# A change to a kernel

A Trainium2 kernel in Tile. Each change is traced through the code before it is run; then its result is given, and at the end why.

## The inputs

From the reference program:

~~~python
kernel_name = 'mk_gnn_resnorm_d1_gnn_r16_466f2a'
~~~

The reference program's inputs, by name, type and shape:

~~~text
x: float32 [3125, 128]
src: int32 [100000]
dst: int32 [100000]
edge_type_5: int32 [100000]
L0_gnn_W_Q: float32 [5, 8, 128, 16]
L0_gnn_W_K: float32 [5, 8, 128, 16]
L0_gnn_W_V: float32 [5, 8, 128, 16]
L0_gnn_attn_bias: float32 [5, 8]
L0_gnn_out_proj_w: float32 [128, 128]
L0_gnn_out_proj_b: float32 [128]
L0_gnn_ln_gamma: float32 [128]
L0_gnn_ln_beta: float32 [128]
~~~

## The kernel

This version passes the check below. Parts that the changes do not touch are left out, as marked.

~~~python
from contextlib import ExitStack
import concourse.bass as bass
import concourse.tile as tile
from concourse import mybir
from concourse._compat import with_exitstack
from concourse.masks import make_identity
F32 = mybir.dt.float32
BF16 = mybir.dt.bfloat16
I32 = mybir.dt.int32
AF = mybir.ActivationFunctionType
ALU = mybir.AluOpType
AX = mybir.AxisListType
PSUM = bass.MemoryType.PSUM
DRAM = bass.MemoryType.DRAM
P = 128
# ... lines 16 to 18 left out
R = 5
HEADS = 8
HD = 16
H = 128
E = 100000
# ... lines 24 to 29 left out
J = 34
# ... lines 31 to 34 left out
GE = 512
T = GE // P
NGR = -(-E // GE)
HG = 99
HR = NGR - HG
G3 = 3
STEPS = [NGR % G3] + [G3] * (NGR // G3)
NST = len(STEPS)
G0 = [sum(STEPS[:k]) for k in range(NST + 1)]
AT = [(k, i) for k in range(NST) for i in range(STEPS[k])]
WN = 25
WR = WN * R
RH = 3
QN = 8
QR = QN * R
NTILE = -(-E // P)
LANES = R * HEADS
L3 = G3 * LANES
SEG = 64
WIDE = GE + 2 * SEG
MW = WIDE + 1
PADS = GE - SEG - (E - (NGR - 1) * GE) + (2 * HG - NGR) * (GE - SEG)
PW = H + HEADS
FAR = 4000
KVB = 4
# ... lines 60 to 67 stand in the diff
SHUT = -(2.0 ** 126)
@with_exitstack
def gnn_kernel(
    ctx: ExitStack,
    tc: tile.TileContext,
    x: bass.AP,
    src: bass.AP,
    dst: bass.AP,
    edge_type: bass.AP,
    w_q: bass.AP,
    w_k: bass.AP,
    w_v: bass.AP,
    attn_bias: bass.AP,
    out_w: bass.AP,
    out_b: bass.AP,
    gamma: bass.AP,
    beta: bass.AP,
    out: bass.AP,
):
# ... lines 87 to 89 left out
    with tc.manual_schedule():
        windowed_path(
            tc, n_bad_i, x, src, dst, edge_type, w_q, w_k, w_v, attn_bias, out_w, out_b,
# ... lines 93 to 95 left out
    with tc.If(n_bad > 0):
        general_path(
            tc, x, src, dst, edge_type, w_q, w_k, w_v, attn_bias, out_w, out_b, gamma, beta, out
        )
assert G0[-1] == NGR
def slack(b):
    n = min(P * b, N)
    e = E * n / N
    return int(5.0 * max(e * (1 - e / E), 0.0) ** 0.5) + 16 if 0 < n < N else 0
def full_at(b):
    last = P * E // N * (b + 1) + slack(b + 1)
    return -(-min(E, last) // GE) - 1 if b < NT - 1 else NGR - 1
def tiles_of(g):
    return -(-min(GE, E - g * GE) // P)
def block_of(g):
    return min(
        b for b in range(NT)
        if b == NT - 1 or P * E // N * (b + 1) - slack(b + 1) >= min(E, (g + 1) * GE)
    )
def windowed_path(
    tc, n_bad_i, x, src, dst, edge_type, w_q, w_k, w_v, attn_bias, out_w, out_b, gamma, beta, out
):
    nc = tc.nc
    ctx = ExitStack()
    const = ctx.enter_context(tc.tile_pool(name="const", bufs=1))
# ... lines 121 to 123 left out
    key_d = dram.tile([NGR, GE], BF16, name="key_d")
    msk_d = dram.tile([NGR, MW], BF16, name="msk_d")
    def keep(name, shape, dt=F32):
        return const.tile(shape, dt, name=name)
    idx = keep("idx", [P, T, NGR], I32)
    nkey = keep("nkey", [P, T, NGR])
    over = keep("over", [P, NGR, R])
    shut = keep("shut", [P, R, NT0], BF16)
    first = keep("first", [1, NGR], I32)
    first15 = keep("first15", [1, NGR * T], I32)
# ... lines 134 to 140 left out
    wq = keep("wq", [P, R, H])
    wkv = keep("wkv", [P, R, 2, H])
    xg = keep("xg", [P, EARLY, H])
    xi = keep("xi", [P, EARLY], I32)
    nkx = keep("nkx", [P, EARLY])
    def kv_tile(name, n):
        pool = ctx.enter_context(tc.tile_pool(name=f"pool_{name}", bufs=1))
        return pool.tile([P, n * T * G3, KVW], F32, name=name)
    early = kv_tile("kv_early", KVA)
    ahead = ctx.enter_context(tc.tile_pool(name="ahead", bufs=1))
    pre = ExitStack()
    load = pre.enter_context(tc.tile_pool(name="load", bufs=1))
    pps = pre.enter_context(tc.tile_pool(name="pps", bufs=1, space=PSUM))
    work = pre.enter_context(tc.tile_pool(name="work", bufs=2))
# ... lines 155 to 162 stand in the diff
    xn = keep("xn", [P, NT, H])
    nc.vector.memset(xn[:, NT - 1, :], 0.0)
    fr = load.tile([1, NGR * T], I32, name="fr")
    nc.vector.memset(fr[:, NTILE:], 0)
# ... lines 167 to 178 stand in the diff
        )
    def load_weights(queue, t, a):
        rows = a.rearrange("r k h d -> (r k) (h d)")
        for p0, p1 in ((0, 32), (32, R * HEADS)):
            queue.dma_start(t[p0:p1, :], rows[p0:p1])
    load_weights(nc.scalar, wn[: R * HEADS, :], w_k)
    load_weights(nc.sync, wn[R * HEADS :, :], w_v)
    load_x(0, 2)
    load_x(2, 4, nc.scalar)
    def load_rows(name, a, pad):
        t = load.tile([HG, 2, GE], I32, name=name)
        nc.vector.memset(t[:, 1, :], pad)
        nc.sync.dma_start(t[:, 0, :], a[: HG * GE].rearrange("(g i) -> g i", i=GE))
        nc.sync.dma_start(
# ... lines 193 to 199 stand in the diff
    mid = SEG + 1
    dst_w = load.tile([HG, 2, mid + GE + SEG], I32, name="dst_w")
    nc.vector.memset(dst_w[:, 1, :], FAR)
    nc.vector.memset(dst_w[:, 0, :mid], -1)
    def rows_of(first, n):
        return bass.AP(
            tensor=dst.tensor, offset=dst.offset + first * GE - mid, ap=[[GE, n], [1, mid + GE + SEG]]
# ... lines 207 to 217 stand in the diff
    dst_r = dst_w[:, :, mid : mid + GE]
    load_x(4, 8)
# ... lines 220 to 239 stand in the diff
        nc.gpsimd.iota(
            t, pattern=pattern, base=base, channel_multiplier=mult,
            allow_small_or_imprecise_dtypes=True,
        )
        return t
    row_of = iota("row_of", [[0, 1]], 1, mult=1)
    wide_at = iota("wide_at", [[1, R * P]], R * P)
    row_at = wide_at[:, :P]
    five = iota("five", [[R, WN]], WN, mult=-1, pool=load)
    relf = iota("relf", [[1, R]], R, pool=load)
    nrel = iota("nrel", [[-1, R]], R, pool=load)
    lane = iota("lane", [[LANES, G3], [HEADS, R], [1, HEADS]], L3, mult=-1, pool=load)
    eps_t = keep("eps_t", [P, 1])
# ... lines 253 to 258 left out
    lo = load.tile([1, NGR], F32, name="lo")
    hi = load.tile([1, NGR], F32, name="hi")
    def lowest(i):
        if i == 0:
            nc.vector.memset(lo, 0.0)
        for b in range(i, NT - 1, 4):
            a, e = (full_at(b + j) + 1 if b + j < NT - 1 else NGR for j in range(2))
            if a < e:
                nc.vector.memset(lo[:, a:e], float(P * (b + 1)))
    def highest(i):
        for b in range(i, NT, 4):
            mine = [g for g in range(NGR) if block_of(g) == b]
            if mine:
                nc.vector.memset(hi[:, mine[0] : mine[-1] + 1], float(P * (b + 1) - 1))
# ... lines 273 to 293 stand in the diff
        xT = work.tile([P, P], F32, name="xT", bufs=6)
        (nc.vector.tensor_copy if b == 0 else nc.scalar.copy)(xT, tp)
        return xT
    xT = {b: turn(b) for b in range(2)}
    kv_to = wkv.rearrange("h r s (k d) -> h s r k d", d=HD)
    q_to = wq.rearrange("h r (k d) -> h r k d", d=HD)
    for n, d0 in enumerate(range(0, HD, 4)):
        wp = pps.tile([P, 4, 2, R, HEADS], F32, name="wp", tag="pr", bufs=4)
        for d in range(4):
            nc.tensor.transpose(
                wp[:, d].rearrange("h s r k -> h (s r k)"), wn[:, d0 + d :: HD],
                ident[: 2 * R * HEADS, : 2 * R * HEADS],
            )
        for s in range(2):
            (nc.scalar.copy if n % 2 else nc.vector.tensor_copy)(
                kv_to[:, s, :, :, d0 : d0 + 4], wp[:, :, s].rearrange("h d r k -> h r k d")
            )
    held = {}
# ... lines 312 to 314 left out
    def query_weights(d0):
        wnq = held["wnq"]
        wp = pps.tile([P, 8, R, HEADS], F32, name="wpq", tag="wp", bufs=2)
        for d in range(8):
            nc.tensor.transpose(
                wp[:, d].rearrange("h r k -> h (r k)"), wnq[:, d0 + d :: HD],
                ident[: R * HEADS, : R * HEADS],
            )
        nc.scalar.copy(q_to[:, :, :, d0 : d0 + 8], wp.rearrange("h d r k -> h r k d"))
    frf = load.tile([1, NGR], F32, name="frf")
    gap = load.tile([P, NGR], F32, name="gap")
    def begins():
        nc.vector.tensor_copy(frf, fr[:, ::T])
        nc.vector.tensor_copy(first, fr[:, ::T])
        nc.vector.tensor_scalar_mul(first15, fr, float(R * 3))
        fp = pps.tile([P, NGR], F32, name="fp", tag="tr", bufs=2)
        nc.tensor.matmul(fp, ones[0:1, :], frf, start=True, stop=True)
        firsts = load.tile([P, NGR], F32, name="firsts")
        nc.vector.tensor_copy(firsts, fp)
        nc.vector.memset(gap[:, 0:1], 0.0)
        nc.vector.tensor_tensor(
            gap[:, 1:], firsts[:, 1:], firsts[:, : NGR - 1], op=ALU.subtract
        )
    def spills():
        nc.vector.scalar_tensor_tensor(
            gap[:, 1:], gap[:, 1:], float(R), nkey[:, T - 1, : NGR - 1],
            op0=ALU.mult, op1=ALU.add,
        )
        nc.vector.tensor_tensor(
            over,
            gap[:, :, None].to_broadcast([P, NGR, R]),
            nrel[:, None, :].to_broadcast([P, NGR, R]),
            op=ALU.is_equal,
# ... lines 348 to 353 left out
    def weights_b():
        for i in range(G3):
# ... lines 356 to 361 left out
    def project_weights():
        nc.vector.tensor_scalar(floor, floor, -4.0, NEG4, op0=ALU.mult, op1=ALU.add)
        nc.vector.tensor_tensor(lift, lift, beta_t[0:1, :], op=ALU.subtract)
        op_ = pps.tile([P, P], F32, name="op_", tag="tr", bufs=2)
        nc.tensor.transpose(op_, ow, ident)
        nc.scalar.copy(out_wT, op_)
    row_in = keep("row_in", [P, 1])
    gather_heads = keep("gather_heads", [P, G3, HEADS])
    def lanes():
        third = load.tile([P, 2], I32, name="third")
        nc.vector.tensor_scalar_mul(third[:, 0:1], row_of, 171.0)
        nc.vector.tensor_scalar(
            third[:, 1:2], third[:, 0:1], 9, None, op0=ALU.arith_shift_right
        )
        nc.vector.tensor_copy(row_in, third[:, 1:2])
        nc.vector.tensor_scalar(rsum, five, 0.0, None, op0=ALU.is_le)
        nc.vector.scalar_tensor_tensor(
            rsum, five, -float(R), rsum, op0=ALU.is_gt, op1=ALU.mult
        )
        nc.vector.tensor_scalar(lane, lane, 0.0, None, op0=ALU.is_equal)
        nc.vector.tensor_reduce(
            gather_heads, lane.rearrange("p (i r k) -> p i k r", r=R, k=HEADS), AX.X, ALU.add
# ... lines 384 to 390 stand in the diff
            pr = pps.tile([P, 4, H], F32, name="pr", tag="pr", bufs=4)
            nc.tensor.matmul(
                pr[:, : c1 - c0, :], xT, wf[:, c0:c1, :], start=True, stop=True
            )
            if n != 1:
                nc.scalar.copy(kvs[:, c0:c1, :], pr[:, : c1 - c0, :])
            else:
                nc.vector.tensor_copy(kvs[:, c0:c1, :], pr[:, : c1 - c0, :])
            done = (c0, c1) if b == NT - 1 else (0, c1)
            if b == NT - 1 or c1 == 2 * R:
                nc.sync.dma_start(
                    rows[:, done[0] * H : done[1] * H],
                    kvs[:n_, done[0] : done[1]].rearrange("p s h -> p (s h)"),
                )
    kvrow = load.tile([HG, 2, GE], F32, name="kvrow")
    keyr = load.tile([HG, 2, GE], F32, name="keyr")
    near = load.tile([HG, 2, T], F32, name="near")
    typr = load.tile([HG, 2, GE], F32, name="typr")
    def keys_a():
# ... lines 410 to 412 left out
        for s in range(2):
            nc.vector.tensor_scalar(
                keyr[:, s, :], dst_r[:, s, :], basef[:, s : s + 1], float(R),
                op0=ALU.subtract, op1=ALU.mult,
# ... lines 417 to 422 left out
    def keys_b():
        nc.vector.tensor_tensor(keyr, keyr, typ_r, op=ALU.add)
        keyb = load.tile([HG, 2, GE], BF16, name="keyb")
        nc.vector.tensor_tensor(
# ... lines 427 to 429 left out
            op=ALU.subtract,
        )
        to_rows(key_d, keyb)
    def keys_c():
        nc.vector.scalar_tensor_tensor(
            kvrow.rearrange("g s i -> g (s i)"), src_r.rearrange("g s i -> g (s i)"), float(R),
            typ_r.rearrange("g s i -> g (s i)"), op0=ALU.mult, op1=ALU.add,
# ... lines 437 to 447 left out
    def along(a, s, put):
        ep = pps.tile([P, T, HG], F32, name="ep", tag="wp", bufs=2)
        for t in range(T):
            nc.tensor.transpose(ep[:, t, :], a[:, s, t * P : (t + 1) * P], ident[:HG, :HG])
# ... lines 452 to 457 left out
    def turn_types(s):
        ep = pps.tile([P, HG, T], F32, name="et", tag="wp", bufs=2)
        for t in range(T):
            nc.tensor.transpose(ep[:, :, t], typr[:, s, t * P : (t + 1) * P], ident[:HG, :HG])
        return ep
    def put_typ(ep, s, r):
        n = HR if s else HG
        nc.vector.tensor_scalar(
            shut[:, r, s * HG * T : (s * HG + n) * T],
            ep[:, :n].rearrange("p g t -> p (g t)"), float(r), SHUT,
            op0=ALU.not_equal, op1=ALU.mult,
        )
    srt = load.tile([HG, 2, GE], BF16, name="srt")
    def sorted_rows():
        nc.vector.tensor_tensor(
            srt[:, :, : GE - 1], dst_r[:, :, : GE - 1], dst_r[:, :, 1:], op=ALU.is_gt
        )
    def count_rows():
        nc.vector.tensor_reduce(vio[:HG, 0:1], srt[:, :, : GE - 1], AX.XY, ALU.add)
    def short_rows():
        nc.vector.tensor_tensor(
            srt[:, :, : GE - SEG], dst_r[:, :, : GE - SEG], dst_r[:, :, SEG:], op=ALU.is_equal
        )
    def count_short():
        nc.vector.tensor_reduce(vio[:HG, 1:2], srt[:, :, : GE - SEG], AX.XY, ALU.add)
    lrf = load.tile([1, 2, NGR], F32, name="lrf")
    def wide_ends():
        nc.vector.tensor_copy(lrf[:, 0, :], lr)
        nc.vector.tensor_tensor(lrf[:, 1, :], lrf[:, 0, :], frf, op=ALU.subtract)
        nc.vector.tensor_scalar(
            lrf[:, 1, :], lrf[:, 1, :], float(WN - 1), None, op0=ALU.is_gt, op1=ALU.add,
# ... lines 489 to 494 left out
    def sorted_ends():
        counted(3, lrf[:, 0, : NGR - 1], frf[:, 1:], ALU.is_gt)
# ... lines 497 to 500 left out
    def short_tiles():
        spans = load.tile([HG, 2, T], F32, name="spans")
        nc.vector.tensor_tensor(
            spans, dst_r[:, :, P - 1 :: P], dst_r[:, :, ::P], op=ALU.subtract
        )
        nc.vector.tensor_scalar(
            spans, spans, float(QN - 1), None, op0=ALU.is_gt, op1=ALU.add,
# ... lines 508 to 510 left out
        nc.vector.tensor_tensor(
            last, lr[:, NGR - 1 :], fr[:, NTILE - 1 : NTILE], op=ALU.subtract
        )
        nc.vector.tensor_scalar(
            vio[0:1, 7:8], last, float(QN - 1), None, op0=ALU.is_gt
        )
    def checks():
        vp = pps.tile([P, 8], F32, name="vp", tag="tr", bufs=2)
        nc.tensor.matmul(vp, ones, vio, start=True, stop=True)
        nc.vector.tensor_reduce(vio[:, 0:1], vp, AX.X, ALU.add)
        nc.vector.tensor_scalar_add(n_bad_i, vio[0:1, 0:1], -float(PADS + 1))
    typ_ep = {}
    def types(s, rs):
        def run():
            if s not in typ_ep:
                typ_ep[s] = turn_types(s)
            for r in rs:
                put_typ(typ_ep[s], s, r)
        return run
    def late_x():
# ... lines 531 to 537 stand in the diff
        4: [late_x, lambda: highest(0), lambda: highest(1)],
        5: [lanes],
        6: [weights_b, lambda: highest(2), lambda: highest(3)],
        7: [keys_a],
        8: [keys_c],
        9: [lambda: along(kvrow, 0, put_idx)],
        10: [lambda: along(kvrow, 1, put_idx), begins],
        11: [keys_b],
        12: [sorted_rows, short_tiles],
        13: [masks_a],
        14: [masks_b, wide_ends],
        15: [count_rows, sorted_ends],
        16: [short_rows, early_ends],
        17: [count_short, late_ends],
        18: [types(0, (0, 1)), load_query_weights],
        19: [types(0, (2, 3)), types(0, (4,))],
        20: [lambda: fetch_keys(0)],
        21: [lambda: fetch_keys(1)],
    }
    def store_rows(b, q3):
        nc.sync.dma_start(
            q_d[b * P * R * 3 : (b + 1) * P * R * 3, :].rearrange("(p c) h -> p (c h)", c=3 * R),
            q3.rearrange("p r s h -> p (r s h)"),
        )
    first_q = 4
    live = {}
    def groups(k):
        return range(G0[k], G0[k + 1]) if 0 <= k < NST else ()
    def starts(table, a, b, engine):
        _, at = nc.values_load_multi_w_load_instructions(
            table[0:1, a:b],
            engines=[engine],
            min_val=0,
            max_val=(N - 1) * (R * 3 if table is first15 else 1),
            skip_runtime_bounds_check_because="destinations are nodes",
        )
        return at
# ... lines 575 to 581 stand in the diff
        live["qw", k] = qw = ahead.tile([3 * QR, TB, H], BF16, name="qw", bufs=3)
        for a in range(B0[k], B0[k + 1], T):
            b = min(a + T, B0[k + 1])
            for j, f in enumerate(starts(first15, a, b, SPE)):
                nc.sync.dma_start(qw[:, a + j - B0[k], :], q_d[bass.ds(f, 3 * QR), :])
    made = {}
    def turned_q(b):
        tp = pps.tile([P, P], F32, name="tp", tag="tr", bufs=2)
# ... lines 590 to 596 stand in the diff
        nc.tensor.matmul(pr[:, :n_], made["xt", b], wq[:, c0:c1, :], start=True, stop=True)
        made["pr", b, c0] = pr[:, :n_]
        nc.scalar.copy(made["q3", b][:, c0:c1, 0, :], pr[:, :n_])
    def parts_q(b, c0, c1):
        pr, q3 = made["pr", b, c0], made["q3", b][:, c0:c1]
        nc.vector.tensor_tensor(pr, pr, q3[:, :, 0, :], op=ALU.subtract)
        nc.scalar.copy(q3[:, :, 1, :], pr)
        nc.vector.tensor_tensor(q3[:, :, 2, :], pr, q3[:, :, 1, :], op=ALU.subtract)
    for b in range(NT):
        if b + 2 < NT:
            xT[b + 2] = turn(b + 2)
        table(b, xT.pop(b))
        for f in side.get(b, ()):
            f()
# ... lines 611 to 615 left out
    for n, (b, c0, c1) in enumerate(halves):
# ... lines 617 to 619 left out
        for h in halves[max(n - 1, 0) : n] + (halves[-1:] if n == len(halves) - 1 else []):
            parts_q(*h)
            if h[1]:
                store_rows(h[0], made["q3", h[0]])
# ... lines 624 to 631 left out
    late = kv_tile("kv_late", KVB - KVA)
    mid = ps.tile([P, 4 * P], F32, name="mid")
    flow = ctx.enter_context(tc.tile_pool(name="flow", bufs=2))
    def place(k):
        at = k % KVB
        return (early, at * T * G3) if at < KVA else (late, (at - KVA) * T * G3)
    def runs(a, b):
        out_ = []
        for q in range(a, b):
            k = AT[q // T][0]
            kv, at = place(k)
            at += q - T * G0[k]
            if out_ and out_[-1][0] is kv and out_[-1][2] == at:
                out_[-1][2] += 1
# ... lines 646 to 652 stand in the diff
                continue
            ((kv, at, _),) = runs(q, q + 1)
            nc.gpsimd.indirect_dma_start(
                out=kv[:, at, :], out_offset=None, in_=kv_d[:, :],
                in_offset=bass.IndirectOffsetOnAxis(
                    ap=idx[:, q % T, q // T : q // T + 1], axis=0
                ),
            )
    def turn_q(b):
        tp = mid[:, 3 * P :]
        nc.tensor.transpose(tp, xn[:, b, :], ident)
        live["tp", b] = tp
    def turned(b):
        live["xT", b] = xT = flow.tile([P, P], F32, name="xTq", bufs=1)
        nc.scalar.copy(xT, live.pop(("tp", b)))
    def queries(b, c0, c1):
        if c0 == 0:
            live["q3", b] = flow.tile([P, R, 3, H], BF16, name="q3", bufs=2)
        pr = ps.tile([P, c1 - c0, H], F32, name="prq", tag="fin")
        nc.tensor.matmul(pr, live["xT", b], wq[:, c0:c1, :], start=True, stop=True)
        live["pr", b, c0] = pr, live["q3", b][:, c0:c1], c1 - c0
    def first_part(b, c0):
        pr, q3, n = live["pr", b, c0]
        nc.scalar.copy(q3[:, :, 0, :], pr)
    def remainder(b, c0):
        pr, q3, n = live.pop(("pr", b, c0))
        nc.vector.tensor_tensor(pr, pr, q3[:, :, 0, :], op=ALU.subtract)
        live["rem", b, c0] = pr, q3
    def second_part(b, c0):
        rem, q3 = live["rem", b, c0]
        nc.scalar.copy(q3[:, :, 1, :], rem)
    def third_part(b, c0):
        rem, q3 = live.pop(("rem", b, c0))
        nc.vector.tensor_tensor(q3[:, :, 2, :], rem, q3[:, :, 1, :], op=ALU.subtract)
    def store_q(b):
        live.pop(("xT", b))
        store_rows(b, live.pop(("q3", b)))
    def fetch_masks(k):
        n = len(groups(k))
        live["mk", k] = mk = flow.tile([L3, MW], BF16, name="mk", bufs=3)
        rows = msk_d[G0[k] : G0[k] + n]
        nc.sync.dma_start(
            mk[: n * LANES, :],
            bass.AP(tensor=rows.tensor, offset=rows.offset, ap=[[MW, n], [0, LANES], [1, MW]]),
# ... lines 697 to 703 stand in the diff
        live["hot", k] = hot
    def spread_q(k):
        hot, qw = live.pop(("hot", k)), live.pop(("qw", k))
        n = B0[k + 1] - B0[k]
        live["qe", k] = qe = ps.tile([P, T * G3, H], F32, name="qe")
        dest = [qe[:, j, :] for j in range(min(n, T * G3))]
        if k == 0:
            live["qe0"] = qe0 = ps.tile([P, H], F32, name="qe0", tag="fin")
            dest = [qe0] + dest
        for j in range(n):
            nc.tensor.matmul(
                dest[j], hot[:, j * P : (j + 1) * P], qw[:, j, :], start=True, stop=True
            )
    def heads(a):
        return a.rearrange("p g (k d) -> p g k d", d=HD)
    def products(k):
        a, b = B0[k], B0[k + 1]
        qe = live.pop(("qe", k))
        if k == 0:
            ((kv, c0, c1),) = runs(0, 1)
            nc.vector.tensor_tensor(
                kv[:, c0, :H], kv[:, c0, :H], live.pop("qe0"), op=ALU.mult
# ... lines 726 to 728 left out
        for kv, c0, c1 in runs(a, b):
            m = n + c1 - c0
            nc.vector.tensor_tensor(
                kv[:, c0:c1, :H], kv[:, c0:c1, :H], qe[:, n:m], op=ALU.mult
            )
            n = m
    def lanes_of(k):
        if ("lx", k) not in live:
            live["lx", k] = flow.tile([P, T * (G3 + 1), R, HEADS], F32, name="lx", bufs=2)
# ... lines 738 to 750 left out
    def logits(k):
        n = len(groups(k))
        lx = lanes_of(k)
        live["lt", k] = ps.tile([P, T * GE // 2], F32, name="lt")
        into = lx.rearrange("p (u j) r k -> p j u r k", u=T)
        a, m = max(B0[k], 1), B0[k + 1] - max(B0[k], 1)
        if k == 0:
            l0 = flow.tile([P, T * G3, HEADS], F32, name="lg", bufs=1)[:, :1]
# ... lines 759 to 761 left out
            nc.vector.memset(lx[P - SEG :, (T - 2) * (G3 + 1)], 0.0)
        lg = flow.tile([P, T * G3, HEADS], F32, name="lg", bufs=1)[:, :m]
        n = 0
        for kv, c0, c1 in runs(a, B0[k + 1]):
# ... lines 766 to 770 left out
    def closed_lanes(k):
        n, lg, lx = len(groups(k)), live.pop(("lg", k)), live["lx", k]
        into = lx.rearrange("p (u j) r k -> p j u r k", u=T)
        a, m = max(B0[k], 1), lg.shape[1]
        if m == T * n:
            closed(into[:, 1 : n + 1], lg, a)
        else:
            closed(into[:, 1:n], lg[:, : T * (n - 1)], a)
            closed(into[:, n : n + 1, : T - 1], lg[:, T * (n - 1) :], a + T * (n - 1))
            nc.vector.memset(lx[:SEG, (T - 1) * (G3 + 1) + n], 0.0)
    def pass_on(k):
        n = len(groups(k))
        if k + 1 < NST:
# ... lines 784 to 790 left out
    def turned_lanes(k, c, p, w, t, j):
        n = len(groups(k))
        j += (t + T - 1) % T * (G3 + 1)
        nc.tensor.transpose(
            live["lt", k][: n * LANES, c : c + w],
            live["lx", k][p : p + w, j : j + n].rearrange("p g r k -> p (g r k)"),
            ident[p : p + w, p : p + w],
        )
    def turn_logits(k):
# ... lines 800 to 802 left out
        turned_lanes(k, 2 * SEG + GE, 0, SEG, 0, 1)
    def keep_logits(k):
        n = len(groups(k)) * LANES
        ls = flow.tile([L3, GE], F32, name="ls", bufs=2)
        nc.scalar.copy(ls[:n], live["lt", k][:n, 2 * SEG : 2 * SEG + GE])
        live["ls", k] = ls
    def early_places(k):
        e = early_at[k]
        live["diag"] = at = flow.tile([P, R * P], F32, name="diag", bufs=1)
        nc.scalar.activation(at, wide_at, AF.Abs, bias=nkx[:, e : e + 1], scale=1.0)
        nc.scalar.activation(at, at, AF.Relu, bias=1.0, scale=-1.0)
    def early_turn(k, lt):
        e, at = early_at[k], live.pop("diag")
        for c0, c1 in ((0, GE), (GE, R * P)):
            nc.tensor.matmul(lt[:, c0:c1], xg[:, e, :], at[:, c0:c1], start=True, stop=True)
        live["xr"] = flow.tile([P, R * P], F32, name="xr", bufs=1)
    def early_turned(lt):
        nc.scalar.copy(live["xr"], lt[:, : R * P])
    def early_rows(k):
        xr = live.pop("xr")
# ... lines 823 to 828 left out
    def early_keep(k):
        ((kv, c0, _),) = runs(B0[k + 1] - 1, B0[k + 1])
        nc.scalar.copy(kv[:, c0, :], live.pop("rows"))
    def scans(k):
        n = len(groups(k)) * LANES
        mk, lt = live.pop(("mk", k)), live["lt", k][:n, SEG : SEG + WIDE]
# ... lines 835 to 840 left out
    def less_max(k):
        n = len(groups(k)) * LANES
        lt, ls = live.pop(("lt", k)), live["ls", k]
        nc.vector.scalar_tensor_tensor(
            ls[:n], lt[:n, 2 * SEG : 2 * SEG + GE], floor[:n], ls[:n],
            op0=ALU.max, op1=ALU.subtract,
# ... lines 847 to 851 left out
    def turn_exps(k):
        n = len(groups(k))
        ls = live.pop(("ls", k))
# ... lines 855 to 862 left out
    def weights(k):
        n = T * len(groups(k))
        live["wv", k] = wv = flow.tile([P, T * G3, PW], F32, name="wv")
        nc.scalar.copy(wv[:, :n, H:], live["ex", k])
    def weigh(k, g0=0, g1=None):
        a, b = T * g0, T * (len(groups(k)) if g1 is None else g1)
        wv, ex = live["wv", k], live["ex", k]
        kv, at = place(k)
        nc.vector.tensor_tensor(
            heads(wv[:, a:b, :H]), heads(kv[:, at + a : at + b, H:]),
            ex[:, a:b, :, None].to_broadcast([P, b - a, HEADS, HD]), op=ALU.mult,
        )
    def places(g):
        k, i = AT[g]
        if k == NST - 1:
            at = end_slot()[:, i * T * WR :][:, : T * WR].rearrange("p (t w) -> p t w", t=T)
        else:
            at = flow.tile([P, T, WR], F32, name="at", bufs=5)
        n = tiles_of(g)
        for t in range(n):
            nc.scalar.activation(
                at[:, t, :], row_at[:, :WR], AF.Abs, bias=nkey[:, t, g : g + 1], scale=1.0
            )
        nc.scalar.activation(at[:, :n], at[:, :n], AF.Relu, bias=1.0, scale=-1.0)
        live["at", g] = at
    def sums(g):
        k, i = AT[g]
        pp = total(k)[:, i]
        at, wv = live.pop(("at", g)), live["wv", k]
        end = tiles_of(g) - 1
        for t in range(end + 1):
# ... lines 894 to 900 left out
            nc.tensor.matmul(
                pp[:WR], at[:, t, :], wv[:, T * i + t, :], start=(t == 0), stop=(t == end)
            )
        if i == 0:
            live.pop(("wv", k - 1), None)
    def both(k):
        if ("both", k) not in live:
            live["both", k] = ps.tile([P, G3 * (PW + HEADS + WN)], F32, name="both")
        return live["both", k]
    def total(k):
        return both(k)[:, : G3 * PW].rearrange("p (g c) -> p g c", g=G3)
    def norm(k):
        n, pp = len(groups(k)), total(k)
        tot = live["both", k][:, G3 * PW : G3 * (PW + HEADS)].rearrange("p (g c) -> p g c", g=G3)[:WR, :n]
# ... lines 915 to 921 stand in the diff
            den[:, :, :, None].to_broadcast([WR, n, HEADS, HD]),
            op=ALU.mult,
        )
        live["o5", k] = o5
        live.pop(("both", k))
    def relations(k, room=None):
        o5 = live.pop(("o5", k))
        if room is None:
            room = both(k + 1)[:, G3 * (PW + HEADS) :]
        live["nodes", k] = nodes = room[:, : G3 * WN].rearrange("p (g w) -> p g w", g=G3)
        for i, g in enumerate(groups(k)):
            nc.tensor.matmul(nodes[:, i], o5[:, i], rsum[:WR], start=True, stop=True)
    def by_node(k):
        for i, f in enumerate(starts(first, G0[k], G0[k + 1], ACTE)):
            nc.scalar.copy(oT[:, bass.ds(f, WN)], live["nodes", k][:, i])
    def end_slot():
        kv, at = place(NST - 4)
        return kv.rearrange("p n c -> p (n c)")[:, at * KVW : (at + T * G3) * KVW]
# ... lines 940 to 955 left out
    def pair():
        return flow.tile([P, 2, nc.vector.BN_AGGR_DIM], F32, name="mv", bufs=4)
    def moments(mv, h, n):
        stats = flow.tile([P, nc.vector.BN_STATS_DIM], F32, name="stats")
# ... lines 960 to 968 left out
    def residual(b):
# ... lines 970 to 973 left out
        h = flow.tile([P, H], F32, name="h", bufs=2)
        nc.vector.tensor_tensor(h[:n], live.pop(("pj", b))[:n], xb[:n], op=ALU.add)
        moments(live["mv", b][:, 0, :], h[:n], n)
        live["h", b] = h
    def roots(b, c0=0, c1=2):
        sd = flow.tile([P, 2], F32, name="sd")
# ... lines 980 to 983 left out
    def norms(b):
        sd, c0, c1 = live.pop(("sd", b))
        mv = live["mv", b]
        nc.vector.reciprocal(sd[:, c0:c1], sd[:, c0:c1])
        if b < NT and c0 == 0:
            n = min(P, N - b * P)
            h = live.pop(("h", b))
            nc.vector.scalar_tensor_tensor(
                h[:n], h[:n], mv[:n, 0, 0:1], gamma_t[:n], op0=ALU.subtract, op1=ALU.mult
            )
            y = flow.tile([P, H], F32, name="y")
            nc.vector.scalar_tensor_tensor(
                y[:n], h[:n], sd[:n, 0:1], xn[:n, b, :], op0=ALU.mult, op1=ALU.add
# ... lines 997 to 1003 left out
        if b and c1 == 2:
            n = min(P, N - (b - 1) * P)
            z = flow.tile([P, H], F32, name="z")
            nc.vector.tensor_scalar(
                z[:n], live.pop(("y", b - 1))[:n], mv[:n, 1, 0:1], sd[:n, 1:2],
                op0=ALU.subtract, op1=ALU.mult,
            )
            live["z", b - 1] = z
    def store_z(b):
        n = min(P, N - b * P)
        z = live.pop(("z", b))
# ... lines 1015 to 1020 left out
        done_at[b] = max(done_at[b], done_at[b - 1] + 1)
    begun = max(b for b in range(NT) if done_at[b] < NST)
    block_at = {k: b for b, k in done_at.items() if b < begun}
    q_from = {}
    for b in range(first_q, NT):
        q = T * min(g for g in range(NGR) if min(block_of(g) + 1, NT - 1) >= b)
        q_from[b] = max(k for k in range(NST) if B0[k] <= q) - 6
    for b in range(NT - 2, first_q - 1, -1):
        q_from[b] = min(q_from[b], q_from[b + 1] - 2)
    assert q_from[first_q] >= 0
    q_at = {k: b for b, k in q_from.items()}
    for k in range(AHEAD):
        gather(k)
    fetch_rows(0)
    fetch_rows(1)
    fetch_masks(0)
    fetch_masks(1)
    spot(0)
    spread_q(0)
    spot(1)
    fetch_keys(2)
    fetch_rows(2)
    def take(k):
        if k + 3 < NST:
            fetch_keys(k + 3)
            fetch_rows(k + 3)
        if k + 2 < NST:
            fetch_masks(k + 2)
    def half(k):
        if k - 1 in q_at:
            return q_at[k - 1], 0, RH
        return (q_at[k - 2], RH, R) if k - 2 in q_at else (None, 0, 0)
    for k in range(NST):
        new, old = k >= 1, k >= 2
        q0, (q, c0, c1), (q1, d0, _) = q_at.get(k), half(k), half(k - 1)
        done, rooted = block_at.get(k), block_at.get(k - 1)
        place_g, sum_g = list(groups(k - 1)), list(groups(k - 1))
        def place_next():
            if place_g:
                places(place_g.pop(0))
        def sum_next():
            if sum_g:
                sums(sum_g.pop(0))
        soon, near = k + 2 in early_at, k + 1 in early_at
# ... lines 1065 to 1071 left out
        if k == NST - 2:
            places(G0[k + 1])
        elif k == NST - 1:
            place_next()
            place_g.append(G0[k] + 1)
        products(k)
        if k + 1 < NST:
# ... lines 1079 to 1095 left out
        if k + AHEAD < NST:
# ... lines 1097 to 1101 left out
        if k == NST - 1:
# ... lines 1103 to 1117 left out
        if k < NST - 1:
            place_next()
        if k == NST - 1:
            places(G0[k] + 2)
        if k + 2 < NST:
            spot(k + 2)
# ... lines 1124 to 1126 left out
        if k == NST - 1:
# ... lines 1128 to 1145 left out
        if k < NST - 1:
# ... lines 1147 to 1150 left out
    k = NST - 1
    rest = [begun, begun + 1, begun + 2]
    g = list(groups(k))
    assert rest[-1] == NT - 1 and done_at[begun - 1] < k - 1 and done_at[begun] < k
    assert full_at(rest[1]) < G0[k] and len(g) == G3
    room = ps.tile([P, T * G3, H], F32, name="qe").rearrange("p n h -> p (n h)")
    fin = ps.tile([P, RH * H], F32, name="prq", tag="fin")
    live["both", k] = room[:, : G3 * (PW + HEADS + WN)]
    weights(k)
    roots(begun)
    for i in range(G3):
# ... lines 1162 to 1164 left out
    relations(k - 1, room[:, GE:])
# ... lines 1166 to 1172 left out
    relations(k, room[:, 2 * GE :])
# ... lines 1174 to 1188 left out
def general_path(
    ctx: ExitStack,
    tc: tile.TileContext,
    x: bass.AP,
    src: bass.AP,
    dst: bass.AP,
    edge_type: bass.AP,
    w_q: bass.AP,
    w_k: bass.AP,
    w_v: bass.AP,
    attn_bias: bass.AP,
    out_w: bass.AP,
    out_b: bass.AP,
    gamma: bass.AP,
    beta: bass.AP,
    out: bass.AP,
):
    nc = tc.nc
    const = ctx.enter_context(tc.tile_pool(name="const", bufs=1))
# ... lines 1208 to 1221 left out
    load = load_ctx.enter_context(tc.tile_pool(name="load", bufs=1))
    def load_edges(name, a, pad):
# ... lines 1224 to 1228 left out
        rest = E - 127 * C
        nc.sync.dma_start(t[127:128, :rest], a[127 * C : E].rearrange("(p c) -> p c", p=1))
        return t
    dst_t = load_edges("dst_t", dst, 0)
# ... lines 1233 to 1239 left out
    ident = const.tile([P, P], F32, name="ident")
    make_identity(nc, ident)
# ... lines 1242 to 1255 left out
    before = const.tile([P, P], F32, name="before")
    nc.vector.tensor_scalar(before, step_i, 0.0, None, op0=ALU.is_gt)
# ... lines 1258 to 1266 left out
    nc.vector.scalar_tensor_tensor(
        pay[:, :, 0], typ_t, float(NP), src_t, op0=ALU.mult, op1=ALU.add
    )
    nc.vector.scalar_tensor_tensor(
        pay[:, :, 1], typ_t, float(NP), dst_t, op0=ALU.mult, op1=ALU.add
    )
    def scatter(table, group):
        for j in range(C):
# ... lines 1275 to 1280 left out
            tc.declare_no_dep(st.ins, group=group, reason="every edge has a row of its own")
            tc.add_to_no_dep_group(group, st.ins)
# ... lines 1283 to 1288 left out
    def rank_by_digit(n_values):
# ... lines 1290 to 1292 left out
        with tc.For_i(0, n_values, 1):
            nc.vector.tensor_scalar(here, digit, value, None, op0=ALU.is_equal)
            nc.vector.tensor_tensor_scan(run, ones_c, here, 0.0, op0=ALU.mult, op1=ALU.add)
# ... lines 1296 to 1299 left out
            nc.vector.scalar_tensor_tensor(run, run, off, here, op0=ALU.add, op1=ALU.mult)
# ... lines 1301 to 1320 left out
    def transposed(in_, name):
        t = ps.tile([P, P], F32, name=name, tag="tr", bufs=2)
        nc.tensor.transpose(t, in_, ident)
        return t
    out_wT = const.tile([P, H], F32, name="out_wT")
    with tc.tile_pool(name="proj", bufs=2) as proj:
# ... lines 1327 to 1341 left out
        for i in range(NT):
# ... lines 1343 to 1345 left out
            kvs = proj.tile([P, R, 2, H], F32, name="kvs")
            kvf = kvs.rearrange("p r s h -> p (r s) h")
            for n, (b0, b1) in enumerate(((0, 4), (4, 7), (7, 11), (11, 15))):
                pr = ps.tile([P, 4, H], F32, name="pr", bufs=3)
# ... lines 1350 to 1361 left out
            nc.sync.dma_start(kv_rows[i * P : (i + 1) * P], kvs.rearrange("p r s h -> p r (s h)"))
    last_i = const.tile([P, P], I32, name="last_i")
    with tc.tile_pool(name="hist", bufs=2) as hist:
# ... lines 1365 to 1370 left out
        for g in range(NG):
            hot = hist.tile([P, 2, J, P], BF16, name="hot")
            for s in range(2):
                nc.vector.tensor_tensor(
                    hot[:, s],
                    lane[:, None, :].to_broadcast([P, J, P]),
                    digits[:, s, g * J : (g + 1) * J, None].to_broadcast([P, J, P]),
                    op=ALU.is_equal,
                )
            for j in range(J):
                nc.tensor.matmul(
                    table,
                    hot[:, 0, j, :],
                    hot[:, 1, j, :],
# ... lines 1385 to 1395 left out
        nc.vector.tensor_tensor_scan(
            first[:, 1:], ones, ends[:, 1, :], first0, op0=ALU.mult, op1=ALU.add
# ... lines 1398 to 1400 left out
        nc.vector.scalar_tensor_tensor(last, n_edges, 0.0, last, op0=ALU.is_gt, op1=ALU.mult)
        nc.vector.tensor_scalar_add(last_i, last, float(EP))
# ... lines 1403 to 1410 left out
    with tc.tile_pool(name="flow", bufs=2) as flow:
        old = None
        for g in range(NG):
            j0 = g * J
            q = flow.tile([P, J, QW], F32, name="q")
            kv = flow.tile([P, J, KVW], F32, name="kv")
# ... lines 1417 to 1426 left out
            st = flow.tile([P, J, SW], F32, name="st")
# ... lines 1428 to 1430 left out
            nc.vector.tensor_tensor(q[:, :, :H], q[:, :, :H], kv[:, :, :H], op=ALU.mult)
            lg = flow.tile([P, J, HEADS], F32, name="lg")
# ... lines 1433 to 1446 left out
            ex = flow.tile([P, 2, J, HEADS], F32, name="ex")
            nc.vector.tensor_tensor(ex[:, 1], lg, m, op=ALU.subtract)
            if old is None:
                nc.vector.memset(ex[:, 0, 0, :], 0.0)
            else:
                nc.vector.tensor_tensor(
                    ex[:, 0, 0, :], old[:, J - 1, H + HEADS :], m[:, 0, :], op=ALU.subtract
                )
            nc.vector.tensor_tensor(ex[:, 0, 1:, :], m[:, :-1, :], m[:, 1:, :], op=ALU.subtract)
# ... lines 1456 to 1464 left out
            nc.vector.tensor_tensor(
# ... lines 1466 to 1468 left out
                op=ALU.mult,
            )
            nc.vector.tensor_copy(s, ex[:, 1])
            for c in range(H + HEADS):
                k = c // HD if c < H else c - H
                nc.vector.tensor_tensor_scan(
# ... lines 1475 to 1478 left out
                    op0=ALU.mult,
# ... lines 1480 to 1484 left out
    with tc.tile_pool(name="carry", bufs=1) as carry:
# ... lines 1486 to 1489 left out
        same = carry.tile([P, P], F32, name="same")
        nc.vector.scalar_tensor_tensor(
# ... lines 1492 to 1495 left out
            op0=ALU.is_equal,
            op1=ALU.mult,
        )
        shut = carry.tile([P, P], F32, name="shut")
        nc.vector.tensor_scalar(
            shut, transposed(same, "same_t"), 1.0, BIG, op0=ALU.subtract, op1=ALU.mult
# ... lines 1502 to 1510 left out
        for k in range(HEADS):
            row = transposed(cm[:, k : k + 1].to_broadcast([P, P]), "cm_row")
            nc.vector.tensor_scalar(
                part[:, k, :], row, tm[:, k : k + 1], 0.0, op0=ALU.subtract, op1=ALU.max
            )
        nc.scalar.activation(part, part, AF.Exp, scale=-0.25)
        nc.vector.tensor_tensor(
            part, part, same[:, None, :].to_broadcast([P, HEADS, P]), op=ALU.mult
# ... lines 1519 to 1526 left out
        nc.vector.tensor_scalar(lead, idx[:, :, 1], key0, None, op0=ALU.is_equal)
# ... lines 1528 to 1542 left out
        nc.vector.tensor_tensor(f[:, 0, :], got[:, H + HEADS :], nm, op=ALU.subtract)
        nc.vector.tensor_tensor(f[:, 1, :], cm, nm, op=ALU.subtract)
        nc.scalar.activation(f, f, AF.Exp, scale=0.25)
        add = carry.tile([P, H + HEADS], F32, name="add")
        for t, a, n in ((new, got, 0), (add, came, 1)):
            nc.vector.tensor_tensor(
# ... lines 1549 to 1551 left out
                op=ALU.mult,
            )
            nc.vector.tensor_tensor(
                t[:, H : H + HEADS], a[:, H : H + HEADS], f[:, n, :], op=ALU.mult
# ... lines 1556 to 1563 left out
    with tc.tile_pool(name="node", bufs=3) as node:
        def normed(y, h):
# ... lines 1566 to 1572 left out
            nc.vector.tensor_scalar(y, h, mv[:, 0:1], sd, op0=ALU.subtract, op1=ALU.mult)
        for i in range(NT):
# ... lines 1575 to 1586 left out
            o5 = node.tile([P, R, HEADS, HD], F32, name="o5")
            for r in range(R):
                nc.vector.tensor_tensor(
                    o5[:, r],
                    sg[:, r, :H].rearrange("p (k d) -> p k d", k=HEADS),
                    den[:, r, :, None].to_broadcast([P, HEADS, HD]),
                    op=ALU.mult,
                )
            o = node.tile([P, H], F32, name="o")
            nc.vector.tensor_reduce(o, o5.rearrange("p r k d -> p (k d) r"), AX.X, ALU.add)
# ... lines 1597 to 1605 left out
            nc.vector.tensor_tensor(y, y, gamma_t, op=ALU.mult)
# ... lines 1607 to 1612 left out
_INS = [
    "x",
    "src",
    "dst",
# ... lines 1617 to 1643 left out
~~~

## The check

Each version is built for the chip and then run in the instruction-level simulator with its race detector on. The run must end, and the outputs must be finite and agree with the reference within bounds. A version can fail by a data race, a semaphore race, a deadlock, NaN or inf, wrong values, a read of memory that it has not written, or a refusal by the build. The simulator fills memory that was never written with NaN and refuses most reads of bytes that still belong to an earlier tile. Tile gives a tile its slot at its first write; tiles of one tag take their slots in the order in which the code first writes them, while other ready work may be reordered; a deadlock over slots is found when the kernel is built. The race detector takes semaphore waits and drains, with what follows from them, as order. Queue order serves between TensorE's matmuls and transposes, except in the row-tile case below; on another engine it does not order a compute instruction's write after an earlier compute instruction's read, whatever the distance. It also counts as data races, when nothing orders them, two engines on one PSUM bank and 32-partition quadrant, reads included; two matmuls from different row tiles of one tiling mode into one bank and quadrant; and two Pool instructions in which different Q7 cores both read or both write the same 16 partitions, the cores being counted from each operand's start partition. A wait on an engine's compute instruction covers its earlier compute instructions. Most reads of SBUF or PSUM bytes last written under another tensor's name are refused, padding included.

## Change 1, to the kernel above

~~~diff
--- before.py
+++ after.py
@@ -60,8 +60,8 @@
 KVA = 2
 AHEAD = 3
 EARLY0 = 2
-EARLY3 = 21
-EARLY = 2 * EARLY3
+ROUND, OFROUND, ROUNDS = 7, 6, 9
+EARLY = OFROUND * ROUNDS
 NT0 = NGR * T
 B0 = [0] + [T * g + 1 for g in G0[1:-1]] + [NT0]
 TB = T * G3 + 1
@@ -155,8 +155,10 @@
     zero = load.tile([P, GE], BF16, name="zero")
     nc.vector.memset(zero, 0.0)
     none = pps.tile([P, GE], F32, name="none", tag="pr", bufs=4)
-    for _ in range(18):
-        nc.tensor.matmul(none, zero[:, :P], zero, start=True, stop=True)
+    def busy(n):
+        for _ in range(n):
+            nc.tensor.matmul(none, zero[:, :P], zero, start=True, stop=True)
+    busy(14)
     ident = keep("ident", [P, P])
     make_identity(nc, ident)
     full = (NT - 1) * P
@@ -167,12 +169,14 @@
     wn = load.tile([2 * R * HEADS, H * HD], F32, name="wn", tag="wn")
     se = load.tile([EARLY, 2, P], I32, name="se")
     for i, a in enumerate((src, edge_type)):
-        for j in range(2):
-            at = a.offset + T * G0[EARLY0 + j + 1] * P
-            nc.gpsimd.dma_start(
-                se[j * EARLY3 : (j + 1) * EARLY3, i, :],
-                bass.AP(tensor=a.tensor, offset=at, ap=[[3 * T * G3 * P, EARLY3], [1, P]]),
-            )
+        at = a.offset + T * G0[EARLY0 + 1] * P
+        step = T * G3 * P
+        nc.gpsimd.dma_start(
+            se[:, i, :],
+            bass.AP(
+                tensor=a.tensor, offset=at, ap=[[ROUND * step, ROUNDS], [step, OFROUND], [1, P]]
+            ),
+        )
     def load_x(c0, c1, queue=nc.sync):
         queue.dma_start(
             xn[:, c0:c1, :], x[c0 * P : c1 * P].rearrange("(i p) h -> p i h", p=P)
@@ -193,7 +197,7 @@
             t[: HR - 1, 1, :], a[HG * GE : (NGR - 1) * GE].rearrange("(g i) -> g i", i=GE)
         )
         rest = E - (NGR - 1) * GE
-        nc.gpsimd.dma_start(
+        nc.scalar.dma_start(
             t[HR - 1 : HR, 1, :rest], a[(NGR - 1) * GE :].rearrange("(g i) -> g i", g=1)
         )
         return t
@@ -207,11 +211,11 @@
         )
     nc.sync.dma_start(dst_w[1:HG, 0, :], rows_of(1, HG - 1))
     nc.sync.dma_start(dst_w[: HR - 1, 1, :], rows_of(HG, HR - 1))
-    nc.gpsimd.dma_start(
+    nc.scalar.dma_start(
         dst_w[0:1, 0, mid:], dst[: GE + SEG].rearrange("(g i) -> g i", g=1)
     )
     rest = E - (NGR - 1) * GE
-    nc.gpsimd.dma_start(
+    nc.scalar.dma_start(
         dst_w[HR - 1 : HR, 1, : mid + rest],
         dst[(NGR - 1) * GE - mid :].rearrange("(g i) -> g i", g=1),
     )
@@ -220,20 +224,21 @@
     src_r = load_rows("src_r", src, 0)
     typ_r = load_rows("typ_r", edge_type, 0)
     lr = load.tile([1, NGR], I32, name="lr")
-    with nc.allow_non_contiguous_dma(reason="one element of each group"):
-        nc.gpsimd.dma_start(
-            fr[:, : NTILE - 1],
-            dst[: (NTILE - 1) * P].rearrange("(o g i) -> o g i", o=1, i=P)[:, :, 0],
-        )
-        nc.gpsimd.dma_start(
-            fr[:, NTILE - 1 : NTILE],
-            dst[(NTILE - 1) * P : (NTILE - 1) * P + 1].rearrange("(o g) -> o g", o=1),
-        )
-        nc.gpsimd.dma_start(
-            lr[:, : NGR - 1],
-            dst[: (NGR - 1) * GE].rearrange("(o g i) -> o g i", o=1, i=GE)[:, :, GE - 1],
-        )
-        nc.gpsimd.dma_start(lr[:, NGR - 1 :], dst[E - 1 : E].rearrange("(o g) -> o g", o=1))
+    def load_singles():
+        with nc.allow_non_contiguous_dma(reason="one element of each group"):
+            nc.gpsimd.dma_start(
+                fr[:, : NTILE - 1],
+                dst[: (NTILE - 1) * P].rearrange("(o g i) -> o g i", o=1, i=P)[:, :, 0],
+            )
+            nc.gpsimd.dma_start(
+                fr[:, NTILE - 1 : NTILE],
+                dst[(NTILE - 1) * P : (NTILE - 1) * P + 1].rearrange("(o g) -> o g", o=1),
+            )
+            nc.gpsimd.dma_start(
+                lr[:, : NGR - 1],
+                dst[: (NGR - 1) * GE].rearrange("(o g i) -> o g i", o=1, i=GE)[:, :, GE - 1],
+            )
+            nc.gpsimd.dma_start(lr[:, NGR - 1 :], dst[E - 1 : E].rearrange("(o g) -> o g", o=1))
     base = load.tile([HG, 2], I32, name="base")
     def iota(name, pattern, n, base=0, mult=0, dt=F32, pool=const):
         t = pool.tile([P, n], dt, name=name)
@@ -273,21 +278,27 @@
     def clear(i):
         n = -(-(N + WN) // 4)
         nc.vector.memset(oT[:, i * n : min((i + 1) * n, N + WN)], 0.0)
-    def early_nodes():
-        sef = load.tile([EARLY, 2, P], F32, name="sef")
-        nc.vector.tensor_copy(sef, se)
-        es = pps.tile([P, 2, EARLY], F32, name="es", tag="wp", bufs=2)
-        for i in range(2):
-            nc.tensor.transpose(es[:, i, :], sef[:, i, :], ident[:EARLY, :EARLY])
-        nc.vector.tensor_copy(xi, es[:, 0, :])
-        for e in [i + j * EARLY3 for i in range(EARLY3) for j in range(2)]:
+    sef = load.tile([EARLY, 2, P], F32, name="sef")
+    def early_turned_up(i):
+        es = pps.tile([P, EARLY], F32, name="es", tag="wp", bufs=2)
+        nc.vector.tensor_copy(sef[:, i, :], se[:, i, :])
+        nc.tensor.transpose(es, sef[:, i, :], ident[:EARLY, :EARLY])
+        return es
+    def early_types():
+        nc.vector.tensor_scalar(
+            nkx, early_turned_up(1), -float(P), row_of, op0=ALU.mult, op1=ALU.subtract
+        )
+    def early_nodes(e0, e1):
+        for e in range(e0, e1):
             nc.gpsimd.indirect_dma_start(
                 out=xg[:, e, :], out_offset=None, in_=x[:, :],
                 in_offset=bass.IndirectOffsetOnAxis(ap=xi[:, e : e + 1], axis=0),
             )
-        nc.vector.tensor_scalar(
-            nkx, es[:, 1, :], -float(P), row_of, op0=ALU.mult, op1=ALU.subtract
-        )
+    nc.vector.tensor_copy(xi, early_turned_up(0))
+    busy(4)
+    early_nodes(0, 4)
+    load_singles()
+    early_nodes(4, EARLY)
     def turn(b):
         tp = pps.tile([P, P], F32, name="tp", tag="tr", bufs=2)
         nc.tensor.transpose(tp, xn[:, b, :], ident)
@@ -384,7 +395,7 @@
         )
     def table(b, xT):
         n_ = P if b < NT - 1 else 64
-        kvs = work.tile([P, R * 2, H], F32, name="kvs", tag="kvs", bufs=3)
+        kvs = work.tile([P, R * 2, H], F32, name="kvs", tag="kvs", bufs=4)
         wf = wkv.rearrange("h r s c -> h (r s) c")
         rows = kv_d[b * P * R : (b * P + n_) * R, :].rearrange("(p r) c -> p (r c)", r=R)
         for n, (c0, c1) in enumerate(((0, 4), (4, 8), (8, 10))):
@@ -531,7 +542,7 @@
         load_x(20, NT - 1)
         nc.sync.dma_start(xn[: N - full, NT - 1, :], x[full:])
     side = {
-        0: [lambda: load_x(8, 11), early_nodes, lambda: clear(0)],
+        0: [lambda: load_x(8, 11), early_types, lambda: clear(0)],
         1: [lambda: load_x(11, 14), lambda: clear(1), lambda: lowest(0), lambda: lowest(1)],
         2: [lambda: load_x(14, 17), lambda: clear(2), lambda: lowest(2), lambda: lowest(3)],
         3: [lambda: load_x(17, 20), weights_a, lambda: clear(3)],
@@ -575,7 +586,7 @@
     SPE, ACTE = mybir.EngineType.SP, mybir.EngineType.Activation
     def fetch_keys(k):
         n = B0[k + 1] - B0[k]
-        live["kt", k] = kt = ahead.tile([3 * QR, TB * P], BF16, name="kt", bufs=2)
+        live["kt", k] = kt = ahead.tile([3 * QR, TB * P], BF16, name="kt", bufs=1)
         keys = key_d.rearrange("g e -> (g e)")[B0[k] * P : B0[k + 1] * P]
         nc.sync.dma_start(kt[:, : n * P], keys.partition_broadcast(3 * QR))
     def fetch_rows(k):
@@ -590,7 +601,7 @@
         nc.tensor.transpose(tp, xn[:, b, :], ident)
         made["xt", b] = xt = work.tile([P, P], F32, name="xT", bufs=6)
         nc.scalar.copy(xt, tp)
-        made["q3", b] = work.tile([P, R, 3, H], BF16, name="q3", tag="kvs", bufs=3)
+        made["q3", b] = work.tile([P, R, 3, H], BF16, name="q3", tag="kvs", bufs=4)
     def product_q(b, c0, c1):
         n_ = c1 - c0
         pr = pps.tile([P, 4, H], F32, name="pr", tag="pr", bufs=4)
@@ -646,7 +657,10 @@
             else:
                 out_.append([kv, at, at + 1])
         return out_
-    early_at = {EARLY0 + 3 * i + j: i + j * EARLY3 for i in range(EARLY3) for j in range(2)}
+    early_at = {
+        EARLY0 + ROUND * i + j: OFROUND * i + j for i in range(ROUNDS) for j in range(OFROUND)
+    }
+    assert max(early_at) < NST - 1
     def gather(k):
         for q in range(T * G0[k], min(T * G0[k + 1], NTILE)):
             if q == T * G0[k] and k - 1 in early_at:
@@ -697,7 +711,7 @@
         )
     def spot(k):
         n = (B0[k + 1] - B0[k]) * P
-        hot = ahead.tile([3 * QR, TB * P], BF16, name="hot", bufs=2)
+        hot = ahead.tile([3 * QR, TB * P], BF16, name="hot", bufs=1)
         nc.vector.tensor_scalar(
             hot[:, :n], live.pop(("kt", k))[:, :n], row_in[: 3 * QR], None, op0=ALU.is_equal
         )
@@ -915,7 +929,7 @@
         nc.vector.tensor_scalar_add(tot, pp[:WR, :n, H:PW], 1e-12)
         den = flow.tile([WR, G3, HEADS], F32, name="den", bufs=1)[:, :n]
         nc.vector.reciprocal(den, tot)
-        o5 = flow.tile([WR, G3, H], F32, name="o5")
+        o5 = flow.tile([WR, G3, H], F32, name="o5", bufs=1)
         nc.vector.tensor_tensor(
             o5[:, :n].rearrange("p g (k d) -> p g k d", d=HD),
             pp[:WR, :n, :H].rearrange("p g (k d) -> p g k d", d=HD),
~~~

### Trace

1. The hunks, in order.
 - Constants: `EARLY3 = 21`, `EARLY = 42` become `ROUND, OFROUND, ROUNDS = 7, 6, 9`, `EARLY = 54`. This sizes `xg`, `xi`, `nkx`, `se`.
 - `busy(n)`: 14 warm-up matmuls into `none` (tag `pr`) first, 4 more later.
 - `se` load: one Pool DMA per array instead of two, with a three-dimensional source.
 - `load_rows` tail and two `dst_w` pieces: Pool queue to Activation queue.
 - `load_singles`: the four `fr`/`lr` DMAs become a function called later.
 - `early_nodes` is split into `early_turned_up`, `early_types`, `early_nodes(e0, e1)`; `es` shrinks to [P, 54], tag `wp`.
 - `kvs`/`q3` tag: bufs 3 to 4. Side 0: `early_types`.
 - `kt`: bufs 2 to 1. `hot`: bufs 2 to 1. `o5`: bufs 2 to 1.
 - `early_at`: new map, with an assert.

2. Constants. NGR = 196, STEPS = [1] + 65 threes, NST = 66, G0[k] = 3k-2 for k ≥ 1. `early_at` maps 2+7i+j to 6i+j: first trip 2→0, 7→5; then 9→6; last 58+5 = 63→53. The assert requires 63 < 65, which holds.

3. Does the `se` DMA fetch the tile that `gather` skips? `gather(k)` skips q = T*G0[k] when k-1 is early, so key k' needs tile T*G0[k'+1]. The source starts at T*G0[3]*P = 4*7*128 = 3584 and steps 1536 per j and 10752 per i. For k' = 63 it starts at 3584 + 8*10752 + 5*1536 = 97280, and 4*G0[64]*128 = 4*190*128 = 97280. The run ends at 97408 < 100000. Row 6i+j of `se` agrees with the map, and all 54 rows of both halves are written. The [9, 6, 128] source against a [54, 128] destination has the shape relation of the `mk` load, `ap=[[MW, n], [0, LANES], [1, MW]]`; the destination's partitions are dim 0 alone. Closed.

4. `none` and tag `pr`: is its slot taken before `busy(4)`? The next printed `pr` tiles are the `wp` tiles of the weight loop, after `turn`, which is after `busy(4)`. Three take free slots and the fourth takes the slot of `none` after its last matmul. The `zero` operand stays in `load`. Closed.

5. Moved queues. `nc.scalar.dma_start` of the tail rows still follows `nc.vector.memset(t[:, 1, :], pad)` in code and writes the same bytes; Tile orders it by tile access. The one-partition shapes are plain copies, legal from Activation. Readers of `fr` and `lr` are `begins` (side 10), `short_tiles` (12) and `wide_ends` (14), all after `load_singles()`. Lines 253 to 258 are left out.

6. The split `early_nodes`. `sef[:, i, :]` is copied from `se` before each transpose; `ident` is made earlier. `xi` is written from `es` before `early_nodes(0, 4)` reads it. `nkx` takes `row_of`, an iota already issued, as its [P, 1] scalar; its PSUM input is one tensor. `es` uses the existing `wp` slots, one bank each, so the total stays 2 + 2 + 4 = 8 banks. All 54 columns of `xi` are used and all 54 slices of `xg` are written. Closed.

7. Six consecutive early steps instead of two. `diag` and `xr` have one buffer and `live["diag"]` one key. The old map already had steps 2 and 3 adjacent, so the pair "`near` for one, `soon` for the next" already occurred; a run of six repeats that pair. The calls are in left-out lines, so no more follows.

8. Space. `xg` grows 12*512 = 6144 bytes, `xi` and `nkx` 48 each: +6240. `kt` and `hot` each lose 13*128*2 = 3328: -6656. `o5` loses 1536 in `flow`. The late phase shrinks by 1952. The pre phase grows by 5120 + 6240 - 6656 = 4704. Its total cannot be formed from the printed lines; the late phase holds `kv_late` (24576) and the `flow` tiles, which the pre phase does not have. No finding.

9. `hot` with one buffer. Order: `spot(0)`, `spread_q(0)`, `spot(1)`. `spread_q(0)` is the last reader of hot 0, so the slot is free in code order before `spot(1)` writes. In the loop `spot(k + 2)` comes late; the place of `spread_q(k + 1)` is left out. The printed start closes.

10. `o5` with one buffer: `relations(k)` pops and reads it; at the tail `relations(k - 1, ...)` is printed before `relations(k, ...)`. The `norm` calls are left out. No fault is shown.

11. `kt` with one buffer. Its first writes are `fetch_keys(0)` at side 20, `fetch_keys(1)` at side 21, and `fetch_keys(2)` after `spot(1)`. Its only reader is `spot(k)`. `spot(0)` stands after the table loop, the `halves` loop, the opening of `late` and `fetch_masks(1)`. With bufs=2 the first two loads had two slots, and `fetch_keys(2)` came after `spot(0)` had freed one. With bufs=1, `fetch_keys(1)` needs the slot of kt 0, which is free only after `spot(0)`. Its instruction, `nc.sync.dma_start(kt[:, : n * P], ...)`, stands on SP well before that.

12. Is that only a delay, or a cycle? After it on SP stand the `kv_d` stores of tables 22 and later, then `store_rows` for the query blocks. `kvs` and `q3` share a tag of four slots. Stores of table 21 precede side 21, so four further tiles get slots without any blocked store. With `E` = 100000 and the sizes printed NT looks like 25 (its line is left out): tables 22, 23, 24 and `q3` of block 0 take the four. `q3` of block 1 needs the slot of `kvs` 22, whose stores follow `fetch_keys(1)` on SP.

13. Block 1's `q3` is first written by `nc.scalar.copy(made["q3", b][:, c0:c1, 0, :], ...)`, and `parts_q` on VectorE reads it. `spot(0)` is a VectorE `tensor_scalar` after that in code. So SP `fetch_keys(1)` → VectorE `spot(0)` → VectorE `parts_q` of block 1 → ScalarE copy → slot of `kvs` 22 → SP store → SP `fetch_keys(1)`. In code order on each engine, the cycle is closed. The fourth `kvs` buffer moves it one tile later and does not break it.

14. Could reordering break it? No data edge forces `fetch_keys(1)` ahead of the stores, so a scheduler free to put those ready stores first would escape. This path runs under `tc.manual_schedule()`, whose name and use point to code order per engine; its rules are not printed. That is the doubt left.

15. In the loop, `fetch_keys(k + 3)` in `take(k)` may precede `spot(k + 2)`. That spot's inputs were fetched an iteration earlier, and the printed lines show no cycle there.

16. Weighing. The early tables, moved DMAs and PSUM use close. The one fault met is slot order on `kt`: a second tile whose first write stands on SP before the stores that VectorE needs to reach the first tile's only reader. It does not depend on timing if queues keep code order, and would be found at build as a slot deadlock. A pass would need work to be reordered around it.

Verdict before the run: it deadlocks (chance of passing: 30 in 100).

### Result

The version deadlocked.

~~~text
DeadlockException: Deadlock detected!
Tile kt_889 (needed by I-890, InstDMACopy from kernel.py::591) is waiting for a slot of tag 'kt' (without tag= or offset=, a tile's tag is its name) of pool 'ahead' (bufs=1); all of that tag's slots are held by kt_872.
Tile q3_939 (needed by I-976, InstTensorCopy from kernel.py::610) is waiting for a slot of tag 'kvs' of pool 'work' (bufs=4); all of that tag's slots are held by kvs_895, kvs_906, kvs_917, q3_934.
Tile pr_999 (needed by I-1000, InstMatmult from kernel.py::608) is waiting for a slot of tag 'pr' (without tag= or offset=, a tile's tag is its name) of pool 'pps' (bufs=4); all of that tag's slots are held by pr_963, pr_974, pr_981, pr_992.
If the tiles on a line above must be live at the same time, raise bufs= for their tag or give some of them another tag.
  line 1654, in kernel: with tile.TileContext(nc) as tc:
~~~

## Trying a fix

Steps 11 to 13 found it: `kt_889` is the tile of `fetch_keys(1)`, held off by `kt_872`; `q3_939` is block 1's, held off by `kvs_895`, whose stores follow I-890. `pr_999` follows. The load of key 1 must come after `spot(0)`.

~~~diff
--- before.py
+++ after.py
@@ -564,5 +564,4 @@
         19: [types(0, (2, 3)), types(0, (4,))],
         20: [lambda: fetch_keys(0)],
-        21: [lambda: fetch_keys(1)],
     }
     def store_rows(b, q3):
@@ -1051,4 +1050,5 @@
     fetch_masks(1)
     spot(0)
+    fetch_keys(1)
     spread_q(0)
     spot(1)
~~~

`fetch_keys(1)` now follows the only reader of the first `kt` tile, so the `kvs` and `q3` stores no longer stand behind it on SP. `spot(1)` still finds its tile, and no buffer or byte is added. In the loop, `fetch_keys(k + 3)` still waits for `spot(k + 2)`, and left-out calls could close a cycle there or over the single `hot`. The space total of the early phase is also unknown. A pass is more likely than not. Chance of passing: 70 in 100.

The patched version passed the check.

The run confirms that the patched order breaks the cycle, and that the loop and the early phase's space, which the forecast left open over left-out lines, hold in the check; the version was not run on a chip. "must come after `spot(0)`" is too strong: behind the last stores on SP the fetch could wait without blocking them. The patch cures the fault and keeps every buffer cut. It gives up only the kernel's early load of key 1 during the tables.

## Why change 1 failed

When all slots of its tag are held, a tile's first write waits until one is released, and under this schedule what stands behind that write on its queue waits too; the message and the code show both. In the passing kernel `bufs=2` gave both early fetches a slot, and `fetch_keys(2)` came after `spot(0)`.

On a chip nothing would be met, since the build ends before a program exists.

On a chip. The build stops while the instructions are being ordered, so no program exists and nothing reaches a chip.

The trace in hindsight. Steps 11 to 13 decided it, and the message bears out their chain. Step 12's guess that NT is 25 fits the tiles that hold the tag. Step 14's doubt about reordering is settled by the build.

Step 7's "a run of six repeats that pair" leaves out that the pairs now follow one another without a gap: the old map held at most two adjacent steps (2, 3, then 5, 6), while the new one holds 2 to 7, so k, k+1 and k+2 can all be early. The patched version keeps that map, so it did no harm in the check.

Steps 7, 9, 10 and 15 rested on left-out lines; the patched version keeps that map and those single buffers, and it passes. The sums of steps 2, 3 and 8 recount correctly.

To carry over. When a tag's `bufs` is cut under `tc.manual_schedule()`, list the first writes and last uses of its tiles in code order; if a tile is first written before the last use of the tile whose slot it needs, follow what stands behind that blocked write on its queue and whether that last use depends on it.
